# A change to a kernel

A Trainium2 kernel in raw Bass. Each change is traced through the code before it is run; then its result is given, and at the end why.

## The inputs

From the reference program:

~~~python
kernel_name = 'mk_macaron_d1_jaxref_r8_98bd3e'
~~~

The reference program's inputs, by name, type and shape:

~~~text
L0_attn_hidden_states: float32 [2, 1024, 512]
L0_attn_w_qkv: float32 [768, 512]
L0_attn_b_qkv: float32 [768]
L0_attn_w_dense: float32 [512, 512]
L0_attn_b_dense: float32 [512]
L0_ffn_w1: float32 [1792, 512]
L0_ffn_mean_w1: float32 [1792, 512]
L0_ffn_w2: float32 [512, 1792]
L0_ffn_mean_w2: float32 [512, 1792]
L0_ffn_w3: float32 [1792, 512]
L0_ffn_mean_w3: float32 [1792, 512]
~~~

## The kernel

This version passes the check below. Parts that the changes do not touch are left out, as marked.

~~~python
import numpy as np
import concourse.bass as bass
from concourse import mybir
F32 = mybir.dt.float32
F16 = mybir.dt.float16
BF16 = mybir.dt.bfloat16
I32 = mybir.dt.int32
I8 = mybir.dt.int8
ALU = mybir.AluOpType
ACT = mybir.ActivationFunctionType
AX = mybir.AxisListType
P = 128
BATCH, SEQ, HID, INTER = 2, 1024, 512, 1792
HEAD, KV_HEADS, Q_PER_KV = 16, 8, 4
TOKEN_TILES = BATCH * SEQ // P
SEQ_TILES = SEQ // P
HB = HID // P
# ... lines 18 to 21 left out
GROUPS = BATCH * KV_HEADS
QW = Q_PER_KV * HEAD
QC, KC = KV_HEADS * QW, KV_HEADS * HEAD
ROT = QC + KC
QKV = ROT + KC
ROWS = 3 * HEAD
MROWS = ROWS + 2
# ... lines 29 to 35 left out
BUF = 4
# ... lines 37 to 69 left out
PAIR_PIECES = [r for r, (kind, _) in enumerate(PIECES) if kind == "pair"]
NPAIR = len(PAIR_PIECES)
WIDE_TURNS = [
# ... lines 73 to 80 left out
SINGLE_TURNS = [
# ... lines 82 to 90 left out
TURN = turns(SINGLE_TURNS, [])
WIDE = turns(WIDE_TURNS, [("qk", 0, o) for o in range(3)])
# ... lines 93 to 96 left out
def build(nc, x_in, w1t, m1t, w3t, m3t, w2t, m2t, wqkvt, b_qkv, wdt, b_d, cos_in, sin_in, out):
    from contextlib import ExitStack
    RADD, RMAX = bass.bass_isa.ReduceOp.add, bass.bass_isa.ReduceOp.max
    ctx = ExitStack()
    base = 16512
    def at(name, shape, dt, offset):
        return nc.alloc_sbuf_tensor_at(name, shape, dt, offset=base + offset)
# ... lines 104 to 112 left out
    B0 = X0 + TOKEN_TILES * HID * 4
    C0 = B0 + 35840
    D0 = C0 + 35840
# ... lines 116 to 135 left out
    ident = at("ident", [P, P], F32, K0)
# ... lines 137 to 146 left out
    part = at("part", [P, 4, 2], F32, K0 + 2368)
    allr = at("allr", [P, 4, 2], F32, K0 + 2400)
    wc = at("wc", [P, 5, 6], F32, K0 + 3008)
    scal = at("scal", [P, 8], F32, K0 + 2528)
    rec = at("rec", [P, 4, Q_PER_KV], F32, K0 + 2560)
    rowmaxes = [at(f"rowmax{i}", [P, SEQ_TILES + SEQ_TILES // 2, 2, 2], F32, K0 + a) for i, a in enumerate((2624, 3712))]
    nm = at("nm", [P, 2, 2, 2, SEQ_TILES], F16, K0 + 2816)
# ... lines 154 to 157 left out
    wq = [at("wq_hi", [P, HB, QKV], F16, B0), at("wq_lo", [P, HB, QKV], F16, B0 + 6144)]
    wq_raw = at("wq_raw", [P, HB * QKV], F32, B0 + 12288)
    xt5 = [at("xt5_hi", [P, HB, CHUNK], F16, B0 + 12288), at("xt5_lo", [P, HB, CHUNK], F16, B0 + 16384)]
    xt6 = [at("xt6_hi", [P, HB, CHUNK], F16, B0 + 24576), at("xt6_lo", [P, HB, CHUNK], F16, B0 + 28672)]
    bq = at("bq", [P, QKV], F32, B0 + 32768)
    W0 = C0 + 8192
    R0 = B0 + 57344
    qkv_raw = [at(f"qkv_raw{i}", [P, QKV], F32, R0 + i * 3072) for i in range(2)]
    rot = [at(f"rot{i}", [P, ROT], F32, R0 + 6144 + i * 2560) for i in range(2)]
    rot_s = at("rot_s", [P, ROT], F32, R0 + 11264)
    v_all = at("v_all", [P, TOKEN_TILES, KV_HEADS, HEAD], F32, W0)
    vs = [at(f"vs{i}", [P, SEQ_TILES, 32], F32, W0 + 8192 + i * 1024) for i in range(BUF)]
    assert R0 + 13824 <= D0 and W0 + 12288 <= R0
    parts_q = at("parts_q", [P, TOKEN_TILES, KV_HEADS * Q_PER_KV, 64], F16, 0)
    parts_k = at("parts_k", [P, TOKEN_TILES, KV_HEADS, 64], F16, 65536)
    context = at("context", [P, SEQ_TILES, KV_HEADS // 2, BATCH, 2 * QW], F32, 0)
# ... lines 174 to 185 stand in the diff
    w1b, w3b, w2b = halves(w1b_all, 0, HB), halves(w32b_all, 0, HB), halves(w32b_all, 2 * W_T, IT)
    assert 57344 + 2 * W_T == X0
    ffn2 = working("b", 8192)
    xt1b = [at("xt1b_hi", [P, HB, CHUNK], F16, 0), at("xt1b_lo", [P, HB, CHUNK], F16, 4096)]
    ps = ctx.enter_context(nc.psum_tensor("ps", [P, 8, 512], F32))
    GATE, UP, DOWN, LNT = 0, 1, 2, 6
    PAIR_BANK, SINGLE_BANK, CTX_BANK = 4, 6, 7
    spill = nc.dram_tensor("spill", [P, 6 * W_T // 2], F16)
    def sem(name):
        return ctx.enter_context(nc.semaphore(name))
    x_loaded = [sem(f"x_loaded{i}") for i in range(CHUNKS)]
    w_loaded = [sem(f"w_loaded{i}") for i in range(15)]
    m_loaded = [sem(f"m_loaded{i}") for i in range(15)]
    tables_loaded, wq_loaded, wd_loaded = sem("tables_loaded"), sem("wq_loaded"), sem("wd_loaded")
    spilled, w1_back, w32_back = sem("spilled"), sem("w1_back"), sem("w32_back")
    consts_ready = sem("consts_ready")
    ones_ready = sem("ones_ready")
    diff_ready, diff2_ready = sem("diff_ready"), sem("diff2_ready")
    sign_ready, abs_ready = sem("sign_ready"), sem("abs_ready")
    bmax_ready = sem("bmax_ready")
    part_ready = sem("part_ready")
    allr_ready = sem("allr_ready")
    weff_ready = sem("weff_ready")
    whi_ready, wlo_ready = sem("whi_ready"), sem("wlo_ready")
    dve_chain = sem("dve_chain")
    pool_chain = sem("pool_chain")
    xnorm_ready = sem("xnorm_ready")
    lnt_full = sem("lnt_full")
    xhi_ready, xlo_ready = sem("xhi_ready"), sem("xlo_ready")
    gate_full, up_full, down_full = sem("gate_full"), sem("up_full"), sem("down_full")
    silu_ready, h_ready = sem("silu_ready"), sem("h_ready")
    hhi_ready, hlo_ready = sem("hhi_ready"), sem("hlo_ready")
    resid_ready = sem("resid_ready")
    out_stored = sem("out_stored")
    qkv_full, raw_ready = sem("qkv_full"), sem("raw_ready")
    turned_ready, rot_ready, sum_ready, v_ready = sem("turned_ready"), sem("rot_ready"), sem("sum_ready"), sem("v_ready")
    qkhi_ready, qklo_ready, kpad_ready = sem("qkhi_ready"), sem("qklo_ready"), sem("kpad_ready")
    vs_ready = sem("vs_ready")
    qkt_full = sem("qkt_full")
    pair_full, single_full = sem("pair_full"), sem("single_full")
    pair_taken, single_taken, wide_taken = sem("pair_taken"), sem("single_taken"), sem("wide_taken")
    max_step = sem("max_step")
# ... lines 228 to 235 stand in the diff
    def first_tile(t):
        return first_h[:, 2 * (t % 2):2 * (t % 2) + 2, 2 * P * (t // 2):2 * P * (t // 2 + 1)]
    def first_split(t, j):
        return first_hs[:, 2 * (t % 2) + j, 4 * P * (t // 2):4 * P * (t // 2 + 1)]
    def slice_of(w, t, p):
        if w < 2:
            return t.rearrange("p (a b) -> p a b", a=HB)[:, :, 2 * P * p:2 * P * (p + 1)]
# ... lines 243 to 245 left out
    def x_tiles_ready(eng, n):
        if n < 4:
            eng.wait_ge(x_loaded[n], 16)
        elif n < 8:
            eng.wait_ge(resid_ready, TPC * (n - 4) + TPC)
        else:
            eng.wait_ge(x2_ready, TPC * (n - 8) + TPC)
    def xt_of(n):
        return {5: xt5, 6: xt6, 7: xt1}.get(n) or (xt0 if n % 2 == 0 else (xt1b if n >= 8 else xt1))
    LN_AT = {4: 4, 8: 5, 12: 6}
    def taken(use):
# ... lines 257 to 262 stand in the diff
    def _(sp):
        x_rows = x_in.rearrange("(n p) h -> p n h", p=P)
        out_rows = out.rearrange("(n p) h -> p n h", p=P)
        def load_x(c):
            sp.dma_start(x[:, TPC * c:TPC * (c + 1), :], x_rows[:, TPC * c:TPC * (c + 1), :]).then_inc(x_loaded[c], 16)
        load_x(0)
        sources = [(w1t, m1t), (w3t, m3t), (w2t, m2t)]
        def load_piece(w, p, which):
# ... lines 271 to 274 left out
            sp.dma_start(to.rearrange("p (t n) -> p t n", t=per), src[:, per * p:per * (p + 1), :])\
# ... lines 276 to 281 left out
        sp.dma_start(cos[:, :, :], cs[0]).then_inc(tables_loaded, 16)
        sp.dma_start(sin[:, :, :], cs[1]).then_inc(tables_loaded, 16)
        for c in range(1, CHUNKS):
            sp.wait_ge(wlo_ready, 2 * SLICES + 2 * c)
            load_x(c)
        sp.wait_ge(whi_ready, 3 * SLICES)
        sp.wait_ge(wlo_ready, 3 * SLICES)
        sp.dma_start(spill.ap(), w_all[:, :]).then_inc(spilled, 16)
        sp.wait_ge(down_full, IT)
        sp.dma_start(wq_raw[:, :].rearrange("p (t n) -> p t n", t=HB), wqkvt.rearrange("(t p) n -> p t n", p=P))\
            .then_inc(wq_loaded, 16)
# ... lines 293 to 299 stand in the diff
            for n in range(4):
                i, b = divmod(n, 2)
                at_row = 64 * b + ROWS + i
# ... lines 303 to 308 stand in the diff
        sp.wait_ge(pv_full, NU * GROUPS)
        sp.wait_ge(single_taken, len(TURN))
        sp.dma_start(w32b_all[:, :], spill.ap()[:, W_T:3 * W_T]).then_inc(w32_back, 16)
        for c in range(CHUNKS):
            sp.wait_ge(resid_ready, TOKEN_TILES + TPC * (c + 1))
            sp.dma_start(out_rows[:, TPC * c:TPC * (c + 1), :], x[:, TPC * c:TPC * (c + 1), :]).then_inc(out_stored, 16)
        sp.wait_ge(out_stored, 16 * CHUNKS)
    @block.gpsimd
    def _(pool):
        steps = [0]
        def chain(ins):
            steps[0] += 1
            ins.then_inc(pool_chain, 1)
            pool.wait_ge(pool_chain, steps[0])
        chain(nc.gpsimd.memset(ident[:, :], 0.0))
        chain(nc.gpsimd.memset(ident16[:, :], 0.0))
        chain(nc.gpsimd.memset(negmask[:, :], 0.0))
        chain(nc.gpsimd.memset(shifted[:, :], 0.0))
        for m in (ident, ident16):
# ... lines 328 to 339 left out
        def down_difference(p):
# ... lines 341 to 344 left out
            nc.gpsimd.tensor_tensor(out=st, in0=st, in1=wbase[slot][:, p * cols:(p + 1) * cols],
                                    op=ALU.subtract).then_inc(diff2_ready, 1)
        def over_partitions(w):
            pool.wait_ge(part_ready, w + 1)
            nc.gpsimd.partition_all_reduce(allr[:, w, 0:1], part[:, w, 0:1], P, RADD).then_inc(allr_ready, 1)
            nc.gpsimd.partition_all_reduce(allr[:, w, 1:2], part[:, w, 1:2], P, RMAX).then_inc(allr_ready, 1)
# ... lines 351 to 358 left out
        H2 = HEAD // 2
        pool.wait_ge(tables_loaded, 48)
        pool.wait_ge(spilled, 16)
        s3 = rot_s[:, :].rearrange("p (h d) -> p h d", d=HEAD)
        for i in range(TOKEN_TILES):
            raw = qkv_raw[i % 2][:, 0:ROT].rearrange("p (h d) -> p h d", d=HEAD)
            pool.wait_ge(raw_ready, i + 1)
            if i:
                pool.wait_ge(sum_ready, i)
            for lo in (0, H2):
                table = sin[:, i % SEQ_TILES, lo:lo + H2].unsqueeze(1).to_broadcast([P, ROT // HEAD, H2])
                nc.gpsimd.tensor_tensor(out=s3[:, :, lo:lo + H2], in0=raw[:, :, H2 - lo:HEAD - lo], in1=table,
# ... lines 371 to 377 stand in the diff
            if g >= GROUPS:
                return
            b, kv = divmod(g, KV_HEADS)
            if g == 0:
                pool.wait_ge(ones_ready, 2 * BUF)
            pool.wait_ge(v_ready, SEQ_TILES * (b + 1))
            if g >= BUF:
                pool.wait_ge(pv_full, NU * (g - BUF + 1))
            nc.gpsimd.tensor_copy(vs[g % BUF][:, :, 0:HEAD], v_all[:, SEQ_TILES * b:SEQ_TILES * (b + 1), kv, :])\
                .then_inc(vs_ready, 1)
        def mask_unit(g, u):
            if not 0 <= g < GROUPS:
                return
            pool.wait_ge(wide_taken, drained(("scores", g, (u, 1))))
# ... lines 392 to 403 stand in the diff
            mask_unit(k - 1, 6)
    @block.scalar
    def _(act):
        dump = ps[:, DOWN:DOWN + 4, :].rearrange("p a b -> p (a b)")
        score_unit = act.alloc_register("score_unit")
        def magnitude(w, p):
            _, slot, first, n, cols = WEIGHTS[w]
# ... lines 411 to 424 left out
        def split_hi(w, p):
            _, slot, first, n, cols = WEIGHTS[w]
            act.wait_ge(weff_ready, SLICES * w + p + 1)
            nc.scalar.activation(half(w, 0, p), slice_of(w, wbase[slot][:, :], p), ACT.Copy,
                                 scale=wc[:, w, 3:4]).then_inc(whi_ready, 1)
        def ln_hi(n, j):
            act.wait_ge(lnt_full, TPC * n + j + 1)
            nc.scalar.copy(xt_of(n)[0][:, :, j * P:(j + 1) * P],
                           ps[:, LNT + j % 2, :].rearrange("p (a b) -> p a b", a=HB)).then_inc(xhi_ready, 1)
        def first_silu(t):
# ... lines 435 to 438 left out
            nc.scalar.activation(first_tile(t), ps[:, FIRST_BANKS[t % 4], :].rearrange("p (a b) -> p a b", a=2),
                                 ACT.Silu, scale=scal[:, 0:1]).then_inc(silu_ready, 1)
        def first_hi(t):
            act.wait_ge(h_ready, t + 1)
            act.wait_ge(wlo_ready, SLICES + t // 2 + 1)
            nc.scalar.copy(first_split(t, 0).rearrange("p (a b) -> p a b", a=2), first_tile(t)).then_inc(hhi_ready, 1)
# ... lines 445 to 495 left out
        def h_hi(T, u, bufs):
# ... lines 497 to 499 left out
            nc.scalar.copy(bufs["hs"][u][0][:, :], bufs["h"][u][:, :]).then_inc(hhi_ready, 1)
        def ffn(f, bufs):
            for c in range(1 - f, CHUNKS):
# ... lines 503 to 507 left out
                if f == 0 and c == 2:
                    act.wait_ge(dve_chain, WQ_READY)
                    nc.scalar.activation(wq[0][:, :, :].rearrange("p a b -> p (a b)"), wq_raw[:, :], ACT.Copy,
                                         scale=wc[:, 3, 3:4]).then_inc(whi_ready, 1)
# ... lines 512 to 537 left out
        def take_qk(g, o):
# ... lines 539 to 542 left out
            nc.scalar.copy(dst, wide(("qk", g, o))[:, 0, :].bitcast(F16)).then_inc(wide_taken, 1)
        def high_parts(i):
# ... lines 545 to 547 left out
            nc.scalar.copy(parts_q[:, i, :, 0:2 * HEAD].rearrange("p h (s d) -> p h s d", d=HEAD),
                           r[:, 0:nq, :].unsqueeze(2).to_broadcast([P, nq, 2, HEAD])).then_inc(qkhi_ready, 1)
            nc.scalar.copy(parts_k[:, i, :, 0:ROWS].rearrange("p h (s d) -> p h s d", d=HEAD)[:, :, 0:3:2, :],
                           r[:, nq:, :].unsqueeze(2).to_broadcast([P, KV_HEADS, 2, HEAD])).then_inc(qkhi_ready, 1)
# ... lines 552 to 564 left out
        def exps(g, u, pair):
# ... lines 566 to 572 left out
            nc.scalar.activation(probs[u % PBUF][:, 2 * pair:2 * pair + 2, 0:q1 - q0],
                                 wide(("scores", g, (u, pair)))[:, :, 0:q1 - q0], ACT.Exp, scale=score_unit)\
                .then_inc(wide_taken, 1)
        def take_rowmax(g):
# ... lines 577 to 581 left out
            nc.scalar.copy(mrow[:, :], wide(("rowmax", g, 0))[0:8 * SEQ_TILES, 0, :].bitcast(F16)[:, 0:P]).then_inc(wide_taken, 1)
        def take_context(g, c):
# ... lines 584 to 588 left out
            nc.scalar.copy(ctx_sb[:, :], ps[:, CTX_BANK, :]).then_inc(ctx_ready, 1)
        act.reg_load(score_unit, es[0:1, 0:1].bitcast(I32))
        for k in range(GROUPS + 2):
# ... lines 592 to 611 left out
            exps(k - 1, 2, 1)
            exps(k - 1, 3, 0)
            exps(k - 1, 3, 1)
            exps(k - 1, 4, 0)
            exps(k - 1, 4, 1)
            exps(k - 1, 5, 0)
            take_context(k - 1, 0)
# ... lines 619 to 632 stand in the diff
        ffn(1, ffn2)
    @block.vector
    def _(dve):
        steps = [0]
        def chain(ins):
            steps[0] += 1
            ins.then_inc(dve_chain, 1)
            dve.wait_ge(dve_chain, steps[0])
        def norm_stats(n):
# ... lines 642 to 652 left out
            chain(nc.vector.tensor_scalar(var, mean_var[:, m, :, 1], EPS, None, ALU.add))
# ... lines 654 to 661 left out
        def normalised(n):
# ... lines 663 to 665 left out
            for j in range(TPC):
                nc.vector.tensor_scalar(xnorm[j][:, :], x[:, TPC * m + j, :], mean_var[:, m, j, 0:1],
                                        rstd[:, m, j:j + 1], ALU.subtract, ALU.mult).then_inc(xnorm_ready, 1)
# ... lines 669 to 671 left out
        def ln_lo(n, j):
            dve.wait_ge(xhi_ready, TPC * n + j + 1)
            nc.vector.tensor_tensor(out=xt_of(n)[1][:, :, j * P:(j + 1) * P],
                                    in0=ps[:, LNT + j % 2, :].rearrange("p (a b) -> p a b", a=HB),
                                    in1=xt_of(n)[0][:, :, j * P:(j + 1) * P], op=ALU.subtract).then_inc(xlo_ready, 1)
        def base_max(w, p):
            _, slot, first, n, cols = WEIGHTS[w]
            dve.wait_ge(m_loaded[first + p], 16)
            nc.vector.tensor_reduce(bmax[:, first + p:first + p + 1], wbase[slot][:, p * cols:(p + 1) * cols],
                                    AX.X, ALU.max, apply_absolute_value=True).then_inc(bmax_ready, 1)
        def difference(w, p):
# ... lines 683 to 686 left out
            nc.vector.tensor_tensor(out=st, in0=st, in1=wbase[slot][:, p * cols:(p + 1) * cols],
                                    op=ALU.subtract).then_inc(diff_ready, 1)
        def power_of_two(w):
            bound, e, s, inv = (wc[:, w, i:i + 1] for i in (1, 2, 3, 4))
            tmp = wc[:, w, 5:6]
            chain(nc.vector.tensor_scalar(bound, bound, 2.0 ** -30, None, ALU.max))
            chain(nc.vector.tensor_scalar(e.bitcast(I32), bound.bitcast(I32), 23, None, ALU.logical_shift_right))
            chain(nc.vector.tensor_scalar(tmp.bitcast(I32), e.bitcast(I32), -1, 268, ALU.mult, ALU.add))
            chain(nc.vector.tensor_scalar(s.bitcast(I32), tmp.bitcast(I32), 23, None, ALU.logical_shift_left))
            chain(nc.vector.tensor_scalar(tmp.bitcast(I32), e.bitcast(I32), -14, None, ALU.add))
            chain(nc.vector.tensor_scalar(inv.bitcast(I32), tmp.bitcast(I32), 23, None, ALU.logical_shift_left))
        def weight_parts(w):
# ... lines 699 to 702 left out
            nc.vector.tensor_reduce(part[:, w, 1:2], bmax[:, first:first + n], AX.X, ALU.max).then_inc(part_ready, 1)
        def weight_stats(w):
            dve.wait_ge(allr_ready, 2 * (w + 1))
# ... lines 706 to 708 left out
        def effective(w, p):
# ... lines 710 to 713 left out
            nc.vector.scalar_tensor_tensor(out=b, in0=slice_of(w, wsign[:, :], p), scalar=wc[:, w, 0:1],
                                           in1=b, op0=ALU.mult, op1=ALU.add).then_inc(weff_ready, 1)
        def split_lo(w, p):
            _, slot, first, n, cols = WEIGHTS[w]
            dve.wait_ge(whi_ready, SLICES * w + p + 1)
            nc.vector.scalar_tensor_tensor(out=half(w, 1, p), in0=slice_of(w, wbase[slot][:, :], p),
                                           scalar=wc[:, w, 3:4], in1=half(w, 0, p), op0=ALU.mult,
                                           op1=ALU.subtract).then_inc(wlo_ready, 1)
        def first_product(t):
# ... lines 723 to 725 left out
            nc.vector.scalar_tensor_tensor(out=tile, in0=ps[:, FIRST_BANKS[t % 4], :].rearrange("p (a b) -> p a b", a=2),
                                           scalar=scal[:, 1:2], in1=tile, op0=ALU.mult, op1=ALU.mult).then_inc(h_ready, 1)
        def first_lo(t):
            dve.wait_ge(hhi_ready, t + 1)
            dve.wait_ge(h_ready, t + 1)
            nc.vector.tensor_tensor(out=first_split(t, 1).rearrange("p (a b) -> p a b", a=2), in0=first_tile(t),
                                    in1=first_split(t, 0).rearrange("p (a b) -> p a b", a=2),
                                    op=ALU.subtract).then_inc(hlo_ready, 1)
# ... lines 734 to 781 left out
        chain(nc.vector.tensor_tensor(out=scal[:, 2:3], in0=scal[:, 4:5], in1=wc[:, 2, 4:5], op=ALU.mult))
# ... lines 783 to 814 left out
        def ffn(f, bufs):
            for c in range(1 - f, CHUNKS):
# ... lines 817 to 842 left out
                if f == 0 and c == 1:
                    dve.wait_ge(wq_loaded, 16)
                    nc.vector.tensor_reduce(part[:, 3, 1:2], wq_raw[:, :], AX.X, ALU.max, apply_absolute_value=True)
                    nc.vector.memset(part[:, 3, 0:1], 0.0).then_inc(part_ready, 1)
                    dve.wait_ge(allr_ready, 8)
# ... lines 848 to 862 left out
                if f == 0 and c == 2:
                    dve.wait_ge(whi_ready, 3 * SLICES + 1)
                    nc.vector.scalar_tensor_tensor(
                        out=wq[1][:, :, :].rearrange("p a b -> p (a b)"), in0=wq_raw[:, :], scalar=wc[:, 3, 3:4],
                        in1=wq[0][:, :, :].rearrange("p a b -> p (a b)"), op0=ALU.mult,
                        op1=ALU.subtract).then_inc(wlo_ready, 1)
# ... lines 869 to 876 left out
        def add_bias(i):
# ... lines 878 to 882 left out
            nc.vector.scalar_tensor_tensor(
                out=qkv_raw[i % 2][:, :].rearrange("p (s n) -> p s n", s=2), in0=ps[:, b0:b0 + 2, 0:QKV // 2],
                scalar=scal[:, 3:4], in1=bq[:, :].rearrange("p (s n) -> p s n", s=2), op0=ALU.mult,
                op1=ALU.add).then_inc(raw_ready, 1)
        def along(i):
            dve.wait_ge(raw_ready, i + 1)
            factor = cos[:, i % SEQ_TILES, :].unsqueeze(1).to_broadcast([P, ROT // HEAD, HEAD])
            nc.vector.tensor_tensor(out=rot[i % 2][:, :].rearrange("p (h d) -> p h d", d=HEAD),
                                    in0=qkv_raw[i % 2][:, 0:ROT].rearrange("p (h d) -> p h d", d=HEAD), in1=factor,
                                    op=ALU.mult).then_inc(rot_ready, 1)
        def add_turned(i):
            dve.wait_ge(rot_ready, i + 1)
            dve.wait_ge(turned_ready, 2 * (i + 1))
            nc.vector.tensor_tensor(out=rot[i % 2][:, :], in0=rot[i % 2][:, :], in1=rot_s[:, :],
                                    op=ALU.add).then_inc(sum_ready, 1)
        def low_parts(i):
# ... lines 899 to 901 left out
            nc.vector.tensor_tensor(out=parts_q[:, i, :, 2 * HEAD:ROWS], in0=r[:, 0:nq, :],
                                    in1=parts_q[:, i, :, 0:HEAD], op=ALU.subtract).then_inc(qklo_ready, 1)
            nc.vector.tensor_tensor(out=parts_k[:, i, :, HEAD:2 * HEAD], in0=r[:, nq:, :],
                                    in1=parts_k[:, i, :, 0:HEAD], op=ALU.subtract).then_inc(qklo_ready, 1)
# ... lines 906 to 920 left out
        def reduce_piece(k, r):
# ... lines 922 to 927 left out
            if kind == "pair":
# ... lines 929 to 939 left out
                nc.vector.tensor_reduce(dst, src, AX.X, ALU.max).then_inc(pair_taken, 1)
                return
            dve.wait_ge(single_full, k * (NP_ - NPAIR) + [q for q in range(NP_) if q not in PAIR_PIECES].index(r) + 1)
            _, slot, j, _, w = parts[0]
            nc.vector.tensor_reduce(rowmax[:, slot, kind, j:j + 1], ps[:, SINGLE_BANK, 0:w], AX.X, ALU.max)\
                .then_inc(single_taken, 1)
        def split_rowmax(k):
            if k >= GROUPS:
                return
            dve.wait_ge(pair_taken, (k + 1) * NPAIR)
            dve.wait_ge(single_taken, taken(("piece", k, max(r for r in range(NP_) if r not in PAIR_PIECES))))
# ... lines 951 to 957 left out
            top = rowmax[:, 0:SEQ_TILES, :, :].rearrange("p t b j -> p (b j) t")
            hi, lo = (nm[:, i, :, :, :].rearrange("p b j t -> p (b j) t") for i in range(2))
            nc.vector.tensor_scalar(hi, top, -1.0 / M_UNIT, None, ALU.mult).then_inc(max_step, 1)
            dve.wait_ge(max_step, 2 * k + 2)
            nc.vector.scalar_tensor_tensor(out=lo, in0=top, scalar=-1.0 / M_UNIT, in1=hi, op0=ALU.mult,
                                           op1=ALU.subtract).then_inc(nm_ready, 1)
        def normalise(g, c):
            if not 0 <= g < GROUPS:
                return
            b, kv = divmod(g, KV_HEADS)
            dve.wait_ge(ctxt_full, g * 2 + c + 1)
            if c or g:
                dve.wait_ge(single_taken, taken(("ctx", g, 0) if c else ("ctx", g - 1, 1)))
            t = ps[:, SINGLE_BANK, :].rearrange("p (t h d) -> p t h d", t=4, h=Q_PER_KV)
            nc.vector.reciprocal(rec[:, :, :], t[:, :, :, HEAD]).then_inc(rec_ready, 1)
            dve.wait_ge(rec_ready, g * 2 + c + 1)
            at_col = QW * (kv % 2)
            dst = context[:, 4 * c:4 * c + 4, kv // 2, b, at_col:at_col + QW].rearrange("p t (h d) -> p t h d", d=HEAD)
# ... lines 976 to 982 stand in the diff
            reduce_piece(k, 3)
            reduce_piece(k, 4)
            reduce_piece(k, 5)
            reduce_piece(k, 6)
            reduce_piece(k, 7)
            reduce_piece(k, 8)
            reduce_piece(k, 9)
# ... lines 990 to 992 left out
            normalise(k - 2, 0)
# ... lines 994 to 998 left out
            reduce_piece(k, 18)
            reduce_piece(k, 19)
            reduce_piece(k, 20)
            reduce_piece(k, 21)
            normalise(k - 2, 1)
            reduce_piece(k, 22)
# ... lines 1005 to 1020 stand in the diff
                ln_lo(8, 2 * (i - 12))
                ln_lo(8, 2 * (i - 12) + 1)
        ffn(1, ffn2)
    @block.tensor
    def _(pe):
        mm, tr = nc.tensor.matmul, nc.tensor.transpose
        PASSES = ((0, 0), (0, 1), (1, 0))
        def ln_transpose(n, j):
# ... lines 1029 to 1032 left out
            for h in range(HB):
                last = tr(ps[:, LNT + j % 2, h * P:(h + 1) * P], xnorm[j][:, h * P:(h + 1) * P], ident[:, :])
            last.then_inc(lnt_full, 1)
        def up_product(bank, w, xt, t, full):
            for k in range(HB):
                for n, (a, b) in enumerate(PASSES):
                    last = mm(ps[:, bank, :], w[a][:, k, bass.ts(t, P)], xt[b][:, k, :],
                              start=(k == 0 and n == 0), stop=(k == HB - 1 and n == 2))
            last.then_inc(full, 1)
# ... lines 1042 to 1049 left out
        def down(T, t, u, w, bufs, first, last_tile):
# ... lines 1051 to 1053 left out
            for j in range(TPC):
                for n, (a, b) in enumerate(PASSES):
                    last = mm(ps[:, DOWN + j, :], hs[a][:, j * P:(j + 1) * P], w[b][:, t, :],
                              start=(first and n == 0), stop=(last_tile and n == 2))
            last.then_inc(down_full, 1)
        def first_chunk():
# ... lines 1060 to 1074 left out
            for t in range(IT):
# ... lines 1076 to 1078 left out
                for j in range(TPC):
                    for n, (a, b) in enumerate(PASSES):
                        last = mm(ps[:, DOWN + j, :], first_split(t, a)[:, j * P:(j + 1) * P], w2s[b][:, t, :],
                                  start=(t == 0 and n == 0), stop=(t == IT - 1 and n == 2))
                last.then_inc(down_full, 1)
# ... lines 1084 to 1139 left out
        def single_free(use):
            if TURN[use]:
                pe.wait_ge(single_taken, TURN[use])
        def wide_free(use):
            if WIDE[use] > 1:
                pe.wait_ge(wide_taken, WIDE[use] - 1)
        def transpose_qk(g, o):
# ... lines 1147 to 1149 left out
            if o == 0:
                pe.wait_ge(qkhi_ready, 2 * SEQ_TILES * (b + 1))
                pe.wait_ge(qklo_ready, 2 * SEQ_TILES * (b + 1))
# ... lines 1153 to 1155 left out
            for tt in range(SEQ_TILES):
                if o < 2:
                    h = Q_PER_KV * kv + 2 * o
                    src = parts_q[:, SEQ_TILES * b + tt, h:h + 2, :].rearrange("p h c -> p (h c)")
                    last = tr(bank[:, tt * P:(tt + 1) * P], src, ident16[:, :])
                else:
                    for at_row in (0, 64):
                        last = tr(bank[at_row:at_row + 64, tt * P:(tt + 1) * P], parts_k[:, SEQ_TILES * b + tt, kv, :],
                                  ident16[:, :])
            last.then_inc(qkt_full, 1)
        def qkv(i):
# ... lines 1167 to 1173 left out
            if i == 1:
                pe.wait_ge(resid_ready, TOKEN_TILES)
# ... lines 1176 to 1180 left out
            for s in range(2):
                for k in range(HB):
                    for n, (a, b) in enumerate(PASSES):
                        last = mm(ps[:, 2 * (i % 2) + s, 0:QKV // 2], xt[a][:, k, j * P:(j + 1) * P],
                                  wq[b][:, k, s * QKV // 2:(s + 1) * QKV // 2],
                                  start=(k == 0 and n == 0), stop=(k == HB - 1 and n == 2))
            last.then_inc(qkv_full, 1)
# ... lines 1188 to 1201 left out
        def score_piece(k, r):
# ... lines 1203 to 1206 left out
            if r == 0:
                pe.wait_ge(wide_taken, drained(("qk", k, 2)))
            if kind == "pair":
                n = k * NPAIR + PAIR_PIECES.index(r)
                if n:
                    pe.wait_ge(pair_taken, n)
                off = 0
                for qt, slot, j, k0, w in parts:
                    for b in (0, 1):
                        last = partial(PAIR_BANK + b, off, b, v, qt, j, k0, w)
                    off += w
                    if k0 + w == P * (qt + 1):
                        for b in (0, 1):
                            lower(PAIR_BANK + b, off - P, b)
                        for b in (0, 1):
                            last = upper(PAIR_BANK + b, off - P, b)
                last.then_inc(pair_full, 1)
# ... lines 1224 to 1226 left out
            for qt, slot, j, k0, w in parts:
                last = partial(SINGLE_BANK, off, kind, v, qt, j, k0, w)
                if k0 + w == P * (qt + 1):
                    lower(SINGLE_BANK, off + w - P, kind)
                    last = upper(SINGLE_BANK, off + w - P, kind)
                off += w
            last.then_inc(single_full, 1)
        def transpose_rowmax(g):
            if not 0 <= g < GROUPS:
                return
            pe.wait_ge(nm_ready, g + 1)
            wide_free(("rowmax", g, 0))
            bank = wide(("rowmax", g, 0))[0:8 * SEQ_TILES, 0, :].bitcast(F16)
            tr(bank[:, 0:P], nm[:, :, :, :, :].rearrange("p i b j t -> p (i b j t)"), ident16[:, :])\
                .then_inc(mt_full, 1)
        def scores_t(g, u, pair):
            if not 0 <= g < GROUPS:
                return
            q0, q1, _ = unit_cols(u)
            kt = UNITS[u][1]
            v = g % BUF
            if u == 0 and pair == 0:
                pe.wait_ge(m_placed, 64 * g + 64)
            wide_free(("scores", g, (u, pair)))
            bank = wide(("scores", g, (u, pair)))
            for b in (0, 1):
                last = mm(bank[:, b, 0:q1 - q0], ka[v][64 * b:64 * b + MROWS, kt * P:(kt + 1) * P],
                          qa[v][64 * b:64 * b + MROWS, pair, q0:q1], start=True, stop=True)
            last.then_inc(st_full, 1)
        def values(g, u):
            if not 0 <= g < GROUPS:
                return
            c, kt = UNITS[u]
            q0, q1, at = unit_cols(u)
            pe.wait_ge(wide_taken, drained(("scores", g, (u, 1))))
            if u in DIAGONAL:
                pe.wait_ge(diag_ready, g * ND + DIAGONAL.index(u) + 1)
            if u == 0:
                pe.wait_ge(vs_ready, g + 1)
            first = u in (0, 4)
            if first and (c or g):
                pe.wait_ge(ctx_ready, g * 2 + c)
            for h in range(Q_PER_KV):
                last = mm(ps[32 * h:32 * h + 32, CTX_BANK, at:512], vs[g % BUF][:, kt, :],
                          probs[u % PBUF][:, h, 0:q1 - q0], start=first, stop=u in (3, NU - 1))
            last.then_inc(pv_full, 1)
        def transpose_context(g, c):
            if not 0 <= g < GROUPS:
                return
            pe.wait_ge(ctx_ready, g * 2 + c + 1)
            single_free(("ctx", g, c))
            for j in range(4):
                last = tr(ps[:, SINGLE_BANK, j * P:(j + 1) * P], ctx_sb[:, j * P:(j + 1) * P], ident[:, :])
            last.then_inc(ctxt_full, 1)
# ... lines 1281 to 1287 stand in the diff
            score_piece(k, 0)
            scores_t(k - 2, 8, 0)
            score_piece(k, 1)
            transpose_qk(k + 1, 0)
            score_piece(k, 2)
            scores_t(k - 2, 8, 1)
            values(k - 2, 6)
            score_piece(k, 3)
            transpose_rowmax(k - 1)
            scores_t(k - 2, 9, 0)
            score_piece(k, 4)
            scores_t(k - 2, 9, 1)
            values(k - 2, 7)
            score_piece(k, 5)
            scores_t(k - 2, 10, 0)
            values(k - 2, 8)
            score_piece(k, 6)
            scores_t(k - 2, 10, 1)
            values(k - 2, 9)
            score_piece(k, 7)
            scores_t(k - 2, 11, 0)
# ... lines 1309 to 1329 left out
            scores_t(k - 1, 2, 1)
            score_piece(k, 17)
            score_piece(k, 18)
            scores_t(k - 1, 3, 0)
            values(k - 1, 1)
            scores_t(k - 1, 3, 1)
            scores_t(k - 1, 4, 0)
            score_piece(k, 19)
            values(k - 1, 2)
            scores_t(k - 1, 4, 1)
            score_piece(k, 20)
            scores_t(k - 1, 5, 0)
            score_piece(k, 21)
            values(k - 1, 3)
            transpose_context(k - 2, 1)
            scores_t(k - 1, 5, 1)
            score_piece(k, 22)
            scores_t(k - 1, 6, 0)
            score_piece(k, 23)
            values(k - 1, 4)
            score_piece(k, 24)
# ... lines 1351 to 1381 stand in the diff
        ffn(1, ffn2, w1b, w3b, w2b)
    ctx.close()
SLICES = IT // 2
LN_STEPS = 4 + 4 + 3 + 12 + 1
WEIGHT_STEPS = 2 + 6
SCAL_READY = LN_STEPS + WEIGHT_STEPS + 2
WQ_READY = SCAL_READY + 2 * WEIGHT_STEPS + 2 + 2 * LN_STEPS + 1 + 6 + 1
def rotation_tables():
    inv = (1.0 / np.float32(1000000.0) ** (np.arange(0, HEAD, 2, dtype=np.float32) / np.float32(HEAD))).astype(np.float32)
# ... lines 1391 to 1393 left out
def kernel(**inputs):
# ... lines 1395 to 1398 left out
    def by_kind(a):
        a = a.reshape(a.shape[:-1] + (KV_HEADS, QKV // KV_HEADS))
        cut = [a[..., lo:hi].reshape(a.shape[:-2] + (-1,)) for lo, hi in ((0, QW), (QW, QW + HEAD), (QW + HEAD, QW + 2 * HEAD))]
# ... lines 1402 to 1416 left out
~~~

## The check

Each version is built for the chip and then run in the instruction-level simulator with its race detector on. The run must end, and the outputs must be finite and agree with the reference within bounds. A version can fail by a data race, a semaphore race, a deadlock, NaN or inf, wrong values, a read of memory that it has not written, or a refusal by the build. The simulator fills memory that was never written with NaN and refuses most reads of bytes that still belong to an earlier tile.

## Change 1, to the kernel above

~~~diff
--- before.py
+++ after.py
@@ -174,12 +174,15 @@
     QA_AT = (D0, D0 + 8192, B0 + 24576, C0)
     qa = [at(f"qa{i}", [P, 2, SEQ], F16, a) for i, a in enumerate(QA_AT)]
     ka = [at(f"ka{i}", [P, SEQ], F16, a + 4096) for i, a in enumerate(QA_AT)]
-    mrow = at("mrow", [8 * SEQ_TILES, P], F16, C0 + 6144)
+    mrow = at("mrow", [8 * SEQ_TILES, P], F16, B0 + 34816)
     probs = [at(f"probs{i}", [P, Q_PER_KV, 512], F32, B0 + i * 8192) for i in range(PBUF)]
     ctx_sb = at("ctx_sb", [P, 512], F32, B0 + 32768)
-    wd = at("wd", [P, HB, HID], F32, R0)
+    wd_raw = at("wd_raw", [P, HB, HID], F32, R0)
+    wd_at = [at(f"wd_at{i}", [P, 2, HID], F16, a) for i, a in enumerate((D0 + 6144, D0 + 14336, B0 + 30720, C0 + 6144))]
+    wd = [at(f"wd_{n}", [P, HB, HID], F16, R0 + 4096 * i) for i, n in enumerate(("hi", "lo"))]
     bd = at("bd", [P, HID], F32, R0 + 8192)
-    ctx_t = [at(f"ctx_t{i}", [P, HB, P], F32, R0 + 10240 + i * 2048) for i in range(2)]
+    ctx_t = [[at(f"ctx_t{n}{i}", [P, HB, P], F16, R0 + 10240 + i * 2048 + j * 1024) for j, n in enumerate(("hi", "lo"))]
+             for i in range(2)]
     assert R0 + 14336 == D0
     w1b_all = at("w1b_all", [P, W_T], F16, 57344)
     w32b_all = at("w32b_all", [P, 2 * W_T], F16, B0)
@@ -228,8 +231,9 @@
     nm_ready, mt_full, m_placed = sem("nm_ready"), sem("mt_full"), sem("m_placed")
     st_full, diag_ready, pv_full = sem("st_full"), sem("diag_ready"), sem("pv_full")
     ctx_ready, ctxt_full, rec_ready = sem("ctx_ready"), sem("ctxt_full"), sem("rec_ready")
-    dt_full, ctx_t_ready, dense_full, bias_ready, x2_ready = (
-        sem("dt_full"), sem("ctx_t_ready"), sem("dense_full"), sem("bias_ready"), sem("x2_ready"))
+    dt_full, ctx_hi_ready, ctx_lo_ready, dense_full, bias_ready, x2_ready = (
+        sem("dt_full"), sem("ctx_hi_ready"), sem("ctx_lo_ready"), sem("dense_full"), sem("bias_ready"), sem("x2_ready"))
+    wd_scaled, wdhi_ready, wdlo_ready, wd_placed = sem("wd_scaled"), sem("wdhi_ready"), sem("wdlo_ready"), sem("wd_placed")
     block = ctx.enter_context(nc.Block())
     WEIGHTS = [(w1s, 0, 0, 4, INTER), (w3s, 1, 4, 4, INTER), (w2s, 2, 8, 7, 2 * HID)]
     FIRST_BANKS = (GATE, UP, LNT, LNT + 1)
@@ -257,6 +261,10 @@
         return TURN[use] + 1
     def drained(use):
         return WIDE[use] + 1
+    def rows_bank(i):
+        return PAIR_BANK if i < SEQ_TILES else PAIR_BANK + i % 2
+    def dense_bank(i):
+        return PAIR_BANK + 1 if i < SEQ_TILES else i % 2
     def wide(use):
         return ps[:, 2 * (WIDE[use] % 2):2 * (WIDE[use] % 2) + 2, :]
     @block.sync
@@ -293,7 +301,7 @@
         sp.dma_start(bq[:, :], b_qkv.partition_broadcast(P)).then_inc(tables_loaded, 16)
         sp.wait_ge(qklo_ready, 2 * TOKEN_TILES)
         sp.wait_ge(v_ready, TOKEN_TILES)
-        sp.dma_start(wd[:, :, :], wdt.rearrange("(t p) n -> p t n", p=P)).then_inc(wd_loaded, 16)
+        sp.dma_start(wd_raw[:, :, :], wdt.rearrange("(t p) n -> p t n", p=P)).then_inc(wd_loaded, 16)
         sp.dma_start(bd[:, :], b_d.partition_broadcast(P)).then_inc(wd_loaded, 16)
         for g in range(GROUPS):
             sp.wait_ge(wide_taken, drained(("rowmax", g, 0)))
@@ -303,6 +311,11 @@
                 sp.dma_start(qa[g % BUF][at_row:at_row + 1, :, :].rearrange("r j (t q) -> r (j t) q", q=P),
                              mrow[2 * SEQ_TILES * n:2 * SEQ_TILES * (n + 1), :])\
                     .then_inc(m_placed, 16)
+            if g == 4:
+                sp.wait_ge(wdlo_ready, HB)
+                for i in range(2):
+                    for n in range(2):
+                        sp.dma_start(wd[i][:, 2 * n:2 * n + 2, :], wd_at[2 * i + n][:, :, :]).then_inc(wd_placed, 16)
         sp.wait_ge(spilled, 16)
         sp.wait_ge(wide_taken, drained(("qk", GROUPS - 1, 2)))
         sp.dma_start(w1b_all[:, :], spill.ap()[:, 0:W_T]).then_inc(w1_back, 16)
@@ -371,7 +384,9 @@
                                         op=ALU.mult).then_inc(turned_ready, 1)
             if i < BUF:
                 nc.gpsimd.memset(vs[i][:, :, HEAD + 1:32], 0.0).then_inc(ones_ready, 1)
-                nc.gpsimd.memset(vs[i][:, :, HEAD:HEAD + 1], 1.0).then_inc(ones_ready, 1)
+                chain(nc.gpsimd.memset(vs[i][:, :, HEAD:HEAD + 1], 1.0))
+                nc.gpsimd.tensor_scalar(vs[i][:, :, HEAD:HEAD + 1], vs[i][:, :, HEAD:HEAD + 1], wc[:, 4, 4:5], None,
+                                        ALU.mult).then_inc(ones_ready, 1)
             if i % 2 == 0 and i < 8:
                 nc.gpsimd.memset(parts_k[:, 4 * (i // 2):4 * (i // 2) + 4, :, ROWS:MROWS], M_UNIT).then_inc(kpad_ready, 1)
         def copy_v(g):
@@ -392,12 +407,29 @@
             p = probs[u % PBUF][:, :, 0:P]
             nc.gpsimd.affine_select(out=p, in_=p, compare_op=ALU.is_ge, fill=0.0, base=0,
                                     pattern=[[0, Q_PER_KV], [1, P]], channel_multiplier=-1).then_inc(diag_ready, 1)
+        def dense_high(n):
+            if n == 0:
+                pool.wait_ge(wd_scaled, 1)
+            chain(nc.gpsimd.tensor_scalar(wd_raw[:, n, :], wd_raw[:, n, :], wc[:, 3, 3:4], None, ALU.mult))
+            nc.gpsimd.tensor_copy(wd_at[n // 2][:, n % 2, :], wd_raw[:, n, :]).then_inc(wdhi_ready, 1)
+        def dense_low(n):
+            pool.wait_ge(wdhi_ready, n + 1)
+            nc.gpsimd.tensor_tensor(out=wd_at[2 + n // 2][:, n % 2, :], in0=wd_raw[:, n, :], in1=wd_at[n // 2][:, n % 2, :],
+                                    op=ALU.subtract).then_inc(wdlo_ready, 1)
+        pool.wait_ge(part_ready, 5)
+        nc.gpsimd.partition_all_reduce(allr[:, 3, 1:2], part[:, 3, 1:2], P, RMAX).then_inc(allr_ready, 1)
         for k in range(GROUPS + 2):
             mask_unit(k - 2, 7)
             mask_unit(k - 2, 8)
             mask_unit(k - 1, 0)
             mask_unit(k - 1, 1)
             copy_v(k)
+            if k == 2:
+                for n in range(HB):
+                    dense_high(n)
+            if k == 3:
+                for n in range(HB):
+                    dense_low(n)
             mask_unit(k - 1, 2)
             mask_unit(k - 1, 3)
             mask_unit(k - 1, 5)
@@ -619,14 +651,13 @@
             exps(k - 1, 5, 1)
             exps(k - 1, 6, 0)
             exps(k - 1, 6, 1)
-        def take_ctx_t(i):
+        def context_high(i):
             act.wait_ge(dt_full, i + 1)
-            if i >= 2:
-                act.wait_ge(dense_full, i - 1)
-            nc.scalar.copy(ctx_t[i % 2][:, :, :].rearrange("p a b -> p (a b)"), ps[:, 4 + i % 2, :])\
-                .then_inc(ctx_t_ready, 1)
-        for i in range(TOKEN_TILES):
-            take_ctx_t(i)
+            act.wait_ge(dense_full, i - 1)
+            nc.scalar.copy(ctx_t[i % 2][0][:, :, :].rearrange("p a b -> p (a b)"), ps[:, rows_bank(i), :])\
+                .then_inc(ctx_hi_ready, 1)
+        for i in range(SEQ_TILES, TOKEN_TILES):
+            context_high(i)
             if i in (12, 13):
                 ln_hi(8, 2 * (i - 12))
                 ln_hi(8, 2 * (i - 12) + 1)
@@ -976,7 +1007,18 @@
             nc.vector.tensor_tensor(out=dst, in0=t[:, :, :, 0:HEAD],
                                     in1=rec[:, :, :].unsqueeze(3).to_broadcast([P, 4, Q_PER_KV, HEAD]),
                                     op=ALU.mult).then_inc(single_taken, 1)
-        for k in range(GROUPS + 2):
+        def dense_bound():
+            dve.wait_ge(wd_loaded, 32)
+            nc.vector.tensor_reduce(part[:, 3, 1:2], wd_raw[:, :, :].rearrange("p t n -> p (t n)"), AX.X, ALU.max,
+                                    apply_absolute_value=True)\
+                .then_inc(part_ready, 1)
+        def dense_scale():
+            dve.wait_ge(allr_ready, 9)
+            chain(nc.vector.tensor_copy(wc[:, 3, 1:2], allr[:, 3, 1:2]))
+            power_of_two(3)
+            chain(nc.vector.tensor_tensor(out=scal[:, 4:5], in0=wc[:, 3, 4:5], in1=wc[:, 4, 4:5], op=ALU.mult))
+            nc.vector.tensor_copy(wc[:, 3, 1:2], allr[:, 3, 1:2]).then_inc(wd_scaled, 1)
+        for k in range(GROUPS):
             reduce_piece(k, 0)
             reduce_piece(k, 1)
             reduce_piece(k, 2)
@@ -1005,16 +1047,76 @@
             reduce_piece(k, 23)
             reduce_piece(k, 24)
             split_rowmax(k)
-        dve.wait_ge(wd_loaded, 32)
+            if k == 0:
+                dense_bound()
+            if k == 1:
+                dense_scale()
         def bias_x(i):
             nc.vector.tensor_tensor(out=x[:, i, :], in0=x[:, i, :], in1=bd[:, :], op=ALU.add).then_inc(bias_ready, 1)
-        bias_x(0)
-        for i in range(TOKEN_TILES):
-            if i + 1 < TOKEN_TILES:
-                bias_x(i + 1)
+        def context_high(i):
+            dve.wait_ge(dt_full, i + 1)
+            if i >= 2:
+                dve.wait_ge(dense_full, i - 1)
+            nc.vector.tensor_copy(ctx_t[i % 2][0][:, :, :].rearrange("p a b -> p (a b)"), ps[:, rows_bank(i), :])\
+                .then_inc(ctx_hi_ready, 1)
+        def context_low(i):
+            dve.wait_ge(ctx_hi_ready, i + 1)
+            hi, lo = (t[:, :, :].rearrange("p a b -> p (a b)") for t in ctx_t[i % 2])
+            nc.vector.tensor_tensor(out=lo, in0=ps[:, rows_bank(i), :], in1=hi, op=ALU.subtract).then_inc(ctx_lo_ready, 1)
+        def add_dense(i):
             dve.wait_ge(dense_full, i + 1)
             dve.wait_ge(bias_ready, i + 1)
-            nc.vector.tensor_tensor(out=x[:, i, :], in0=ps[:, i % 2, :], in1=x[:, i, :], op=ALU.add).then_inc(x2_ready, 1)
+            nc.vector.scalar_tensor_tensor(out=x[:, i, :], in0=ps[:, dense_bank(i), :], scalar=scal[:, 4:5], in1=x[:, i, :],
+                                           op0=ALU.mult, op1=ALU.add).then_inc(x2_ready, 1)
+        context_high(0)
+        context_low(0)
+        bias_x(0)
+        bias_x(1)
+        context_high(1)
+        context_low(1)
+        bias_x(2)
+        bias_x(3)
+        add_dense(0)
+        context_high(2)
+        context_low(2)
+        bias_x(4)
+        bias_x(5)
+        add_dense(1)
+        context_high(3)
+        context_low(3)
+        bias_x(6)
+        bias_x(7)
+        normalise(14, 0)
+        add_dense(2)
+        context_high(4)
+        context_low(4)
+        bias_x(8)
+        bias_x(9)
+        add_dense(3)
+        normalise(14, 1)
+        context_high(5)
+        context_low(5)
+        bias_x(10)
+        bias_x(11)
+        add_dense(4)
+        normalise(15, 0)
+        context_high(6)
+        context_low(6)
+        bias_x(12)
+        bias_x(13)
+        add_dense(5)
+        context_high(7)
+        context_low(7)
+        bias_x(14)
+        bias_x(15)
+        add_dense(6)
+        normalise(15, 1)
+        add_dense(7)
+        context_low(SEQ_TILES)
+        for i in range(SEQ_TILES, TOKEN_TILES):
+            if i + 1 < TOKEN_TILES:
+                context_low(i + 1)
+            add_dense(i)
             if i == 8:
                 layer_norm(8)
             if i in (12, 13):
@@ -1281,7 +1383,7 @@
         pe.wait_ge(raw_ready, TOKEN_TILES)
         for o in range(3):
             transpose_qk(0, o)
-        for k in range(GROUPS + 2):
+        for k in range(GROUPS):
             scores_t(k - 2, 7, 0)
             values(k - 2, 5)
             scores_t(k - 2, 7, 1)
@@ -1351,31 +1453,144 @@
             scores_t(k - 1, 6, 1)
         def transpose_rows(i):
             b, tt = divmod(i, SEQ_TILES)
-            if i >= 2:
-                pe.wait_ge(ctx_t_ready, i - 1)
+            if tt % 4 == 0:
+                pe.wait_ge(single_taken, taken(("ctx", GROUPS * (b + 1) // BATCH - 1, tt // 4)))
+            if i == 0:
+                pe.wait_ge(pair_taken, NPAIR * GROUPS)
+            elif i <= SEQ_TILES:
+                pe.wait_ge(ctx_lo_ready, i)
+            elif i == SEQ_TILES + 1:
+                pe.wait_ge(x2_ready, SEQ_TILES)
+            else:
+                pe.wait_ge(ctx_lo_ready, i - 1)
             for q in range(HB):
-                last = tr(ps[:, 4 + i % 2, q * P:(q + 1) * P], context[:, tt, q, b, :], ident[:, :])
+                last = tr(ps[:, rows_bank(i), q * P:(q + 1) * P], context[:, tt, q, b, :], ident[:, :])
             last.then_inc(dt_full, 1)
-        def project(i):
-            pe.wait_ge(ctx_t_ready, i + 1)
-            if i >= 2:
-                pe.wait_ge(x2_ready, i - 1)
-            for q in range(HB):
-                last = mm(ps[:, i % 2, :], ctx_t[i % 2][:, q, :], wd[:, q, :], start=(q == 0), stop=(q == HB - 1))
-            last.then_inc(dense_full, 1)
-        pe.wait_ge(single_taken, len(TURN))
-        pe.wait_ge(pair_taken, NPAIR * GROUPS)
-        pe.wait_ge(wd_loaded, 32)
-        pe.wait_ge(wide_taken, len(WIDE))
-        pe.wait_ge(ctx_ready, 2 * GROUPS)
+        def project(i, q):
+            if i == 0 and q == 0:
+                pe.wait_ge(wd_placed, 64)
+            if q == 0:
+                pe.wait_ge(ctx_hi_ready, i + 1)
+                pe.wait_ge(ctx_lo_ready, i + 1)
+                if 0 < i < SEQ_TILES:
+                    pe.wait_ge(x2_ready, i)
+                elif i in (SEQ_TILES, SEQ_TILES + 1):
+                    pe.wait_ge(wide_taken, len(WIDE))
+                elif i:
+                    pe.wait_ge(x2_ready, i - 1)
+            for n, (a, b) in enumerate(PASSES):
+                last = mm(ps[:, dense_bank(i), :], ctx_t[i % 2][a][:, q, :], wd[b][:, q, :], start=(q == 0 and n == 0),
+                          stop=(q == HB - 1 and n == 2))
+            if q == HB - 1:
+                last.then_inc(dense_full, 1)
+        scores_t(14, 7, 0)
         transpose_rows(0)
-        for i in range(TOKEN_TILES):
+        project(0, 0)
+        values(14, 5)
+        scores_t(14, 7, 1)
+        project(0, 1)
+        scores_t(14, 8, 0)
+        transpose_rows(1)
+        scores_t(14, 8, 1)
+        project(0, 2)
+        values(14, 6)
+        transpose_rowmax(15)
+        scores_t(14, 9, 0)
+        project(0, 3)
+        scores_t(14, 9, 1)
+        project(1, 0)
+        values(14, 7)
+        scores_t(14, 10, 0)
+        project(1, 1)
+        values(14, 8)
+        scores_t(14, 10, 1)
+        transpose_rows(2)
+        values(14, 9)
+        scores_t(14, 11, 0)
+        project(1, 2)
+        scores_t(14, 11, 1)
+        project(1, 3)
+        values(14, 10)
+        scores_t(15, 0, 0)
+        project(2, 0)
+        scores_t(15, 0, 1)
+        project(2, 1)
+        values(14, 11)
+        scores_t(15, 1, 0)
+        transpose_rows(3)
+        transpose_context(14, 0)
+        scores_t(15, 1, 1)
+        project(2, 2)
+        values(15, 0)
+        scores_t(15, 2, 0)
+        project(2, 3)
+        scores_t(15, 2, 1)
+        project(3, 0)
+        scores_t(15, 3, 0)
+        project(3, 1)
+        values(15, 1)
+        scores_t(15, 3, 1)
+        transpose_rows(4)
+        scores_t(15, 4, 0)
+        project(3, 2)
+        values(15, 2)
+        scores_t(15, 4, 1)
+        project(3, 3)
+        scores_t(15, 5, 0)
+        project(4, 0)
+        values(15, 3)
+        transpose_context(14, 1)
+        scores_t(15, 5, 1)
+        project(4, 1)
+        scores_t(15, 6, 0)
+        transpose_rows(5)
+        values(15, 4)
+        scores_t(15, 6, 1)
+        project(4, 2)
+        scores_t(15, 7, 0)
+        project(4, 3)
+        transpose_context(15, 0)
+        values(15, 5)
+        scores_t(15, 7, 1)
+        project(5, 0)
+        scores_t(15, 8, 0)
+        project(5, 1)
+        scores_t(15, 8, 1)
+        transpose_rows(6)
+        values(15, 6)
+        scores_t(15, 9, 0)
+        project(5, 2)
+        scores_t(15, 9, 1)
+        project(5, 3)
+        values(15, 7)
+        scores_t(15, 10, 0)
+        project(6, 0)
+        values(15, 8)
+        scores_t(15, 10, 1)
+        project(6, 1)
+        values(15, 9)
+        scores_t(15, 11, 0)
+        transpose_rows(7)
+        scores_t(15, 11, 1)
+        project(6, 2)
+        values(15, 10)
+        values(15, 11)
+        transpose_rows(8)
+        project(6, 3)
+        project(7, 0)
+        transpose_context(15, 1)
+        project(7, 1)
+        project(7, 2)
+        project(7, 3)
+        for i in range(SEQ_TILES, TOKEN_TILES):
             if i + 1 < TOKEN_TILES:
                 transpose_rows(i + 1)
             if i in (12, 13):
+                pe.wait_ge(ctx_ready, 2 * GROUPS)
                 ln_transpose(8, 2 * (i - 12))
                 ln_transpose(8, 2 * (i - 12) + 1)
-            project(i)
+            for q in range(HB):
+                project(i, q)
         pe.wait_ge(x2_ready, TOKEN_TILES)
         pe.wait_ge(w1_back, 16)
         pe.wait_ge(w32_back, 16)
~~~

### Trace

1. Hunks in order.
- Allocations: `mrow` moves to B0+34816; `wd` becomes `wd_raw`, four `wd_at` staging tiles and hi/lo `wd`; `ctx_t` becomes hi/lo F16.
- Semaphores: `ctx_hi_ready`, `ctx_lo_ready`, `wd_scaled`, `wdhi_ready`, `wdlo_ready`, `wd_placed`.
- Bank helpers: `rows_bank`, `dense_bank`.
- SP: loads `wd_raw`; at g == 4 copies `wd_at` to `wd`.
- GpSimd: the ones column is multiplied by `wc[:, 4, 4:5]`; a ninth all-reduce; `dense_high` at k=2, `dense_low` at k=3.
- ScalarE: `context_high` only for tiles 8 to 15.
- VectorE: `dense_bound`, `dense_scale`; loop cut to 16; an unrolled tail with `normalise(14..15)`.
- TensorE: loop cut to 16; an unrolled tail that mixes groups 14 and 15 with `project(i, q)`.

2. Does the new layout overlap? `ctx_sb` takes B0+32768 to 34816, and `mrow` 256 bytes after it, below C0 = B0+35840. `bq` holds 768*4 = 3072 bytes there, but TensorE passes `raw_ready, TOKEN_TILES` before any attention transpose, so `bq` is dead. Each `qa` is 4096 bytes and each `ka` 2048, so a+6144 to a+8192 is the hole that `wd_at` (2*512*2 = 2048) fills. C0+8192 is W0, where `v_all` starts, and B0+32768 is `ctx_sb`; both are just cleared. `xt6_lo` ends at B0+32768, but it was read before `raw_ready` 16. What else lived at D0+14336 is in lines left out.

3. `wd` hi and lo (4096 each) lie on `wd_raw` (R0 to R0+8192). SP waits `wdlo_ready, HB`, four increments from the subtractions that read `wd_raw`; each waited `wdhi_ready, n + 1`. So all reads precede the copies. TensorE waits `wd_placed, 64`, which is all four DMAs at 16 each, the full count the Trainium skill's DMA page asks for. The later `w32b_all` load over two `wd_at` tiles waits the final `pv_full`, which TensorE reaches after that wait.

4. Does GpSimd block itself? `pool.wait_ge(part_ready, 5)` stands before its group loop, and the fifth increment is in `dense_bound` after VectorE's k=0. In k=0 `values(-1, ..)` and `mask_unit` return, so TensorE's pieces need no `copy_v`. VectorE finishes k=0 and `wd_loaded` 32 needs only SP. `allr_ready` was 8 and becomes 9, which `dense_scale` awaits at k=1. GpSimd needs `wd_scaled` only at k=2, after the masks and copies for group 0 that VectorE's k=1 depends on. SP's stop at g=4 waits for GpSimd's k=3, whose masks belong to groups 1 and 2, already placed. No cycle there.

5. Are shared scalars safe? `part[:, 3, 1:2]` was read by the all-reduce before `allr_ready` 8, which VectorE awaited. `allr[:, 3, 1:2]` is rewritten only after `part_ready` 5. `power_of_two(3)` overwrites `wc` row 3; its former readers, those that fed `wq` among them, are long done. `wd_scaled` is attached after the chained steps. The old value of `scal[:, 4:5]` is read in printed code only for `scal[:, 2:3]` at the start; any other reader of it would be in lines left out.

6. Who writes `wc[:, 4, 4:5]`? `wc` already had five rows, but the writer is not printed; VectorE lines 848 to 862 and others are left out. GpSimd reads it after `raw_ready, i + 1`, behind VectorE's ffn work. The arithmetic is self-consistent: a ones column of inv makes the context 1/inv larger, and `scal[:, 4:5]` = `wc[:, 3, 4:5]` * `wc[:, 4, 4:5]` undoes it with the weight scale. `ones_ready` still gets 2 per slot, and the in-place multiply sits behind `chain`.

7. PSUM for tiles 0 to 7: rows in bank 4, dense in bank 5. `transpose_rows(0)` waits `pair_taken, NPAIR * GROUPS`, so the pair reads are over. `transpose_rows(i)` waits `ctx_lo_ready, i`; `project(i, 0)` waits `x2_ready, i`. The dense group stays open while scores (0 to 3), context transposes (6) and values (7) run, all other banks, so no `first_mm` clears its bits.
Switch: tile 8 rows in bank 4 wait `ctx_lo_ready, 8`; tile 9 in bank 5 waits `x2_ready, 8`; tile 10 in bank 4 waits `ctx_lo_ready, 9`. Dense 8 and 9 in banks 0 and 1 wait `wide_taken, len(WIDE)`; dense 10 waits `x2_ready, 9`. Every reuse is closed.

8. `ctx_hi_ready` has two incrementing engines. Can ScalarE's first overtake VectorE's eighth? ScalarE's tile 8 needs `dt_full` 9, and `transpose_rows(8)` waited `ctx_lo_ready` 8, after VectorE's `context_high(7)`. So no wait is met by a wrong increment. `ctx_t` reuse: `context_high(i)` waits `dense_full, i - 1`, the end of `project(i - 2)`, on both engines.

9. The unrolled tail, TensorE against VectorE.
- Start: rows 0, high/low 0, `project(0, 0)`; rows 1 needs `ctx_lo_ready` 1, given.
- Middle: `project(2, 0)` waits `x2_ready` 2; `add_dense(1)` needs `project(1, 3)`, earlier. `normalise(14, 0)` stands after `context_low(3)`; TensorE issues rows 3 then `transpose_context(14, 0)`. `add_dense(2)` needs `project(2, 3)`, which follows and waits for nothing newer.
- `normalise(14, 1)` comes after `add_dense(3)`; `project(3, 3)` precedes `transpose_context(14, 1)`, and `project(4, 0)` between them needs only `x2_ready` 4. Good.
- End: rows 8 needs `normalise(15, 0)` and low 7, both ahead of `add_dense(6)`. Then `project(6, 3)` gives `dense_full` 7, `add_dense(6)` gives `x2_ready` 7, `project(7, 0)` goes, `transpose_context(15, 1)` feeds `normalise(15, 1)`, then `project(7, 3)` feeds `add_dense(7)`.
- Rows 9 waits that; `context_low(9)` follows in the loop.

10. ScalarE's order against the tail: the order of score and rowmax uses is kept (8,1 then rowmax 15 then 9,0). `values(15, 4)` waits `ctx_ready` 31, and `take_context(15, 0)` follows `exps(15, 5, 0)`, whose scores come earlier. Where `take_context(14, 1)` stands is in lines left out; `transpose_context(14, 0)` comes after `scores_t(15, 1, 0)`, so that copy standing before `exps(15, 0, 0)` would stall. The printed lines do not show that.

11. Does row reading meet normalise writing? Tiles 0 to 7 read `context[:, tt, q, 0, :]`; groups 14 and 15 write b = 1, disjoint bytes. The wait on `("ctx", 7, tt // 4)` covers the reads, and `("ctx", 15, tt // 4)` the second batch. At i = 12 `ln_transpose` uses banks 6 and 7 behind the last `single_taken` and `ctx_ready, 2 * GROUPS`.

12. Weighing: no fault is established on printed lines. The riskiest new access is the row transpose into bank 5 at tile 9, closed by `pe.wait_ge(x2_ready, SEQ_TILES)`. Remaining doubt is the hidden `wc` row 4, other users of `scal[:, 4:5]`, and ScalarE's hidden order. The forecast is a pass.

Verdict before the run: it passes the check (chance of passing: 77 in 100).

### Result

The version passed the check. It also gave the right result on a Trainium2 chip.

## Why change 1 passed

A near version deadlocked:

~~~text
DeadlockException: Deadlock detected!
simulate(): machine quiescent with 57 timeline(s) still parked — deadlock:
  core 0 I-1360: parked on SemWait { wait: SyncWait { sync_type: semaphore, id: 187, ant_name: Some("st_full"), wait_mode: sem_ge_imm, wait_value: Some(10), wait_reg: None }, receive_overhead_ns: 4 }
  core 0 I-212: parked on SemWait { wait: SyncWait { sync_type: semaphore, id: 182, ant_name: Some("wide_taken"), wait_mode: sem_ge_imm, wait_value: Some(30), wait_reg: None }, receive_overhead_ns: 0 }
[cut]
~~~

From that version to this one:

~~~diff
--- before.py
+++ after.py
@@ -312,5 +312,5 @@
                              mrow[2 * SEQ_TILES * n:2 * SEQ_TILES * (n + 1), :])\
                     .then_inc(m_placed, 16)
-            if g == 2:
+            if g == 4:
                 sp.wait_ge(wdlo_ready, HB)
                 for i in range(2):
@@ -425,8 +425,8 @@
             mask_unit(k - 1, 1)
             copy_v(k)
-            if k == 1:
+            if k == 2:
                 for n in range(HB):
                     dense_high(n)
-            if k == 2:
+            if k == 3:
                 for n in range(HB):
                     dense_low(n)
~~~

The place most likely to break is GpSimd's in-order queue, where the weight split is inserted between masks.

`dense_high(0)` waits `wd_scaled`. Its only increment is in `dense_scale`, which VectorE issues after `split_rowmax(1)`. Placing the split under `if k == 2:` lets GpSimd issue all its k=1 masks first.

In the near version it stood at k=1, ahead of `mask_unit(k - 1, 2)`:
- GpSimd holds group 0's unit 2 mask until `wd_scaled`.
- TensorE's `values(0, 2)` waits for that mask, and `score_piece(1, 20)` to `score_piece(1, 24)` are queued behind it.
- VectorE needs those pieces before `split_rowmax(1)` and `dense_scale`.

The message fits. `st_full` 10 is `scores_t(0, 4, 1)` (2·4+1+1), queued just after `values(k - 1, 2)`. `wide_taken` 30 is likely SP waiting for group 1's row maxima. The printed part of the message names neither `wd_scaled` nor `diag_ready`. That unit 2 is in `DIAGONAL` is likely, its list being left out.

The deciding rule comes from the code: a wait on an in-order queue must not stand ahead of work its own increment depends on. Moving `dense_low` to k=3 and SP's copy to g == 4 does not appear needed to break this cycle (not run).

The trace in hindsight. The forecast was right. Step 4 decided it: "GpSimd needs `wd_scaled` only at k=2, after the masks and copies for group 0 that VectorE's k=1 depends on". That is exactly the order the near version lacked, though the step did not name unit 2 or `values(0, 2)`.

One clause is false: step 9 says that `project(4, 0)` "needs only `x2_ready` 4", but it also waits `ctx_hi_ready` 5 and `ctx_lo_ready` 5. VectorE issues both increments before `add_dense(3)`, so the step's conclusion holds.

Steps 2, 5, 6 and 10 leaned on left-out lines: the tenants of D0+14336, other readers of `scal[:, 4:5]`, the writer of `wc[:, 4, 4:5]`, and where `take_context(14, 1)` stands. The passing run settles these for the checked inputs, and the correct chip result supports it.

To carry over. When work with a new cross-engine wait is inserted into an engine's in-order loop, follow the awaited increment back and check that nothing it depends on is queued behind the wait.
